# A change to a kernel

A Trainium2 kernel in raw Bass. Each change is traced through the code before it is run; then its result is given, and at the end why.

## The inputs

From the reference program:

~~~python
kernel_name = 'mk_macaron_d1_jaxref_r8_c8e35f'
_drawn_inputs = setup_inputs
def setup_inputs(seed: int=0):
    np.random.seed(seed)
    _w = jnp.asarray
    def _L0_attn_setup():
        import jax, jax.numpy as jnp
        import numpy as np
        DIM = 128
        def _circ_conv(x, key):
            D = x.shape[-1]
            return jnp.fft.irfft(jnp.fft.rfft(x, axis=-1) * jnp.fft.rfft(key), n=D, axis=-1)
        def _circ_corr(x, key):
            D = x.shape[-1]
            return jnp.fft.irfft(jnp.fft.rfft(x, axis=-1) * jnp.conj(jnp.fft.rfft(key)), n=D, axis=-1)
        key = jax.random.key(seed)
        k0, k1, k2 = jax.random.split(key, 3)
        B, T, D = (4, 256, DIM)
        x = jax.random.normal(k0, (B, T, D), dtype=jnp.float32)
        bind_key = jax.random.normal(k1, (D,), dtype=jnp.float32) * 0.02
        unbind_key = jax.random.normal(k2, (D,), dtype=jnp.float32) * 0.02
        gate = jnp.ones((1,), dtype=jnp.float32)
        decay = jnp.asarray(0.9, dtype=jnp.float32)
        return {'x': x, 'bind_key': bind_key, 'unbind_key': unbind_key, 'gate': gate, 'decay': decay}
    _L0_attn_in = _L0_attn_setup()
    def _L0_ffn_setup():
        import jax, jax.numpy as jnp
        import numpy as np
        B, T, C, H, E = (1, 32, 128, 256, 8)
        STD = 0.02
        key = jax.random.key(seed)
        ks = jax.random.split(key, 8)
        f32 = jnp.float32
        return {'x': jax.random.normal(ks[0], (B, T, C), f32), 'up': jax.random.normal(ks[1], (E, H, C), f32) * STD, 'gate': jax.random.normal(ks[2], (E, H, C), f32) * STD, 'down': jax.random.normal(ks[3], (E, C, H), f32) * STD, 'router': jax.random.normal(ks[4], (E, C), f32) * STD, 'w_up_s': jax.random.normal(ks[5], (H, C), f32) * STD, 'w_gate_s': jax.random.normal(ks[6], (H, C), f32) * STD, 'w_down_s': jax.random.normal(ks[7], (C, H), f32) * STD}
    _L0_ffn_in = _L0_ffn_setup()
    _d = {'L0_attn_x': _L0_attn_in['x'], 'L0_attn_bind_key': _L0_attn_in['bind_key'], 'L0_attn_unbind_key': _L0_attn_in['unbind_key'], 'L0_attn_gate': _L0_attn_in['gate'], 'L0_attn_decay': _L0_attn_in['decay'], 'L0_ffn_up': _L0_ffn_in['up'], 'L0_ffn_gate': _L0_ffn_in['gate'], 'L0_ffn_down': _L0_ffn_in['down'], 'L0_ffn_router': _L0_ffn_in['router'], 'L0_ffn_w_up_s': _L0_ffn_in['w_up_s'], 'L0_ffn_w_gate_s': _L0_ffn_in['w_gate_s'], 'L0_ffn_w_down_s': _L0_ffn_in['w_down_s']}
    _x0 = _d['L0_attn_x']
    _d['L0_attn_x'] = jax.random.normal(jax.random.fold_in(jax.random.key(seed), 1), (16, 256, 128), dtype=_x0.dtype)
    del _x0
    return _d
def setup_inputs(seed=0):
    import zlib
    import numpy as np
    out = dict(_drawn_inputs(seed))
    spreads = {}
    factors = {'L0_ffn_up': 8.0,
     'L0_ffn_gate': 8.0,
     'L0_ffn_down': 8.0,
     'L0_ffn_router': 8.0,
     'L0_ffn_w_up_s': 8.0,
     'L0_ffn_w_gate_s': 8.0,
     'L0_ffn_w_down_s': 8.0}
    for name, (base, spread) in spreads.items():
        noise = np.random.default_rng([zlib.crc32(name.encode()), seed]).standard_normal(out[name].shape)
        drawn = base * np.exp(spread * noise) if base else spread * noise
        out[name] = jnp.asarray(drawn.astype(out[name].dtype))
    for name, factor in factors.items():
        out[name] = (out[name] * factor).astype(out[name].dtype)
    return out
~~~

## The kernel

This version passes the check below. Parts that the changes do not touch are left out, as marked.

~~~python
from contextlib import ExitStack
import concourse.bass as bass
from concourse import mybir
ALU = mybir.AluOpType
ACT = mybir.ActivationFunctionType
AX = mybir.AxisListType
F32 = mybir.dt.float32
BF16 = mybir.dt.bfloat16
I32 = mybir.dt.int32
P = 128
C = 128
E = 8
SHARED = E
H = 256
HH = H // P
B, T = 16, 256
N = B * T
NT = N // P
TPG = 4
G = NT // TPG
GC = TPG * P
ROW = C + 4
CAP = N + P
# ... lines 24 to 30 stand in the diff
PAIRS = BU // 2
DUMP = N + E * P
EPS = 1e-05
# ... lines 34 to 42 stand in the diff
    return not isinstance(j, int) or j * BU + s + 3 < NBL
def with_blocks(eng, step):
    for s in range(BU):
        step(0, s)
    with eng.Fori(1, NB // BU) as j:
        for s in range(BU):
            step(j, s)
    for b in range(NB // BU * BU, NB):
        step(b // BU, b % BU, more=b + 1 < NB)
def build(nc, x_in, gu_in, dn_in, router_in, bind_in, unbind_in, gate_in, decay_in, out):
    x_dram = x_in.rearrange("b t c -> (b t) c").rearrange("(i p) c -> p i c", p=P)
    out_dram = out.rearrange("b t c -> (b t) c").rearrange("(i p) c -> p i c", p=P)
    dispatched = nc.dram_tensor("dispatched", [E * CAP, ROW], F32, kind="Internal")
    returned = nc.dram_tensor("returned", [DUMP * (E + 1), C], F32, kind="Internal")
    returned_tiles = returned[0:N, :].rearrange("(i p) c -> p i c", p=P)
    with ExitStack() as ctx:
        def sb(name, shape, dt=F32):
            return ctx.enter_context(nc.sbuf_tensor(name, shape, dt))
        def sem(name):
            return ctx.enter_context(nc.semaphore(name))
        gu = sb("gu", [P, E + 1, 2 * H])
        dn = sb("dn", [P, E + 1, HH, C])
        routerT = sb("routerT", [P, E])
        ident = sb("ident", [P, P])
        before = sb("before", [P, P], BF16)
        ones = sb("ones", [P, P], BF16)
        region = sb("region", [P, E], BF16)
        prefer = sb("prefer", [P, TPG * E])
# ... lines 71 to 76 stand in the diff
        pads = sb("pads", [P, E, ROW])
        hank_b = sb("hank_b", [P, P])
        hank_u = sb("hank_u", [P, P])
        mix = sb("mix", [P, C])
        gate = sb("gate", [P, 1])
        decay = sb("decay", [P, 2])
        keep = sb("keep", [P, GC])
        xres = sb("xres", [P, NT, C])
        xn = sb("xn", [P, NT, ROW])
        xa = sb("xa", [P, 2 * TPG, C])
        back = sb("back", [P, NT, C])
        xnT = sb("xnT", [P, 2, GC])
        scanned = sb("scanned", [P, 2, GC])
        st = {k: sb("st_" + k, [P, TPG, 6]) for k in "fa"}
# ... lines 91 to 93 left out
        scale = {k: sb("scale_" + k, [P, NT]) for k in "fa"}
# ... lines 95 to 105 left out
        blk = sb("blk", [P, E])
        blk_upto = sb("blk_upto", [P, E, E])
        blk_end = sb("blk_end", [P, E])
        last_blk = sb("last_blk", [P, 1])
        real_blk = sb("real_blk", [P, NBL])
        past = sb("past", [P, NBL, E])
# ... lines 112 to 118 stand in the diff
        tab_exp = sb("tab_exp", [P, LOADS + 1], I32)
        tab_row = sb("tab_row", [P, NBL], I32)
        sg = sb("sg", [P, HH, GC])
        hs = sb("hs", [P, 2, HH, GC])
        xs = sb("xs", [P, BU, ROW])
# ... lines 124 to 127 left out
        wgu = sb("wgu", [P, WR, 2 * H])
        wdn = sb("wdn", [P, WR, HH * C])
        ey = sb("ey", [P, BU, C])
        bank = [ctx.enter_context(nc.psum_tensor(f"bank{i}", [P, GC], F32)) for i in range(8)]
        tp = {"f": bank[0], "a": bank[1]}
        rt = bank[2]
        o_ps = bank[3]
# ... lines 135 to 137 left out
        table_const = sem("table_const")
        const_chain = sem("const_chain")
        x_in = [sem(f"x_in{i}") for i in range(len(X_LOADS))]
        small_in = sem("small_in")
        shared_in, experts_in = sem("shared_in"), sem("experts_in")
        tanh_done, setup, mix_raw = sem("tanh_done"), sem("setup"), sem("mix_raw")
        bn_done = {k: sem("bn_done_" + k) for k in "fa"}
        stats = {k: sem("stats_" + k) for k in "fa"}
        rstd_done = {k: sem("rstd_done_" + k) for k in "fa"}
        normed = {k: sem("normed_" + k) for k in "fa"}
        turned = {k: sem("turned_" + k) for k in "fa"}
# ... lines 149 to 156 left out
        down_done, half_done = sem("down_done"), sem("half_done")
        totals, tabs, pads_at = sem("totals"), sem("tabs"), sem("pads_at")
        table_ready, pad_sent = sem("table_ready"), sem("pad_sent")
        back_in = [sem(f"back_in{k}") for k in range(G)]
        x1_done, scan_done, mixed = sem("x1_done"), sem("scan_done"), sem("mixed")
# ... lines 162 to 166 left out
        blk_wgu, blk_wdn = sem("blk_wgu"), sem("blk_wdn")
        blk_gu, blk_silu, blk_mul = sem("blk_gu"), sem("blk_silu"), sem("blk_mul")
# ... lines 169 to 175 left out
        def tile(buf, i):
            return buf[:, bass.ds(i, 1), :].rearrange("p a c -> p (a c)")
        def by_tile(ap):
            return ap.rearrange("p (t e) -> p t e", t=TPG)
        def valid(k):
            return 0 <= k < G
        def is_int(j):
            return isinstance(j, int)
        def steps(body, lag, ahead):
            for k in range(-ahead, G + lag):
                body(k)
        def expert_of(digits, b):
            return digits >> 3 * ((b - FETCH) % BU) & E - 1
        def load_digits(eng, i):
            return eng.value_load(tab_exp[0:1, bass.ds(i, 1)], min_val=0, max_val=E ** BU - 1)
        def send_pads(eng, experts):
            for e in experts:
                row = eng.value_load(pad_row[0:1, e:e + 1], min_val=0, max_val=E * CAP - P)
                eng.dma_start(dispatched[bass.ds(row, P), :], pads[:, e, :]).then_inc(pad_sent, 16)
        def stand(eng):
            eng.nop(nofuse=True)
        def wait_pos(eng, s, value):
            if not (isinstance(value, int) and value <= 0):
                eng.wait_ge(s, value)
        @block.sync
        def _(sp):
            def load_x(i):
                lo, hi = X_LOADS[i]
                sp.dma_start(xres[:, lo * TPG:hi * TPG, :], x_dram[:, lo * TPG:hi * TPG, :]).then_inc(x_in[i], 16)
            load_x(0)
            load_x(1)
            sp.dma_start(routerT[:], router_in).then_inc(small_in, 16)
            sp.dma_start(gu[:, SHARED, :], gu_in[:, SHARED, :]).then_inc(shared_in, 16)
            sp.dma_start(dn[:, SHARED, :, :], dn_in[:, SHARED, :, :]).then_inc(shared_in, 16)
            load_x(2)
            for key, hank in ((bind_in, hank_b), (unbind_in, hank_u)):
                windows = bass.AP(key.tensor, 0, [[1, P], [1, P]])
                sp.dma_start(hank[:], windows).then_inc(small_in, 16)
            sp.dma_start(gate[:], gate_in.partition_broadcast(P)).then_inc(small_in, 16)
            sp.dma_start(decay[:, 0:1], decay_in.partition_broadcast(P)).then_inc(small_in, 16)
            load_x(3)
            sp.dma_start(gu[:, 0:E, :], gu_in[:, 0:E, :]).then_inc(experts_in, 16)
            sp.dma_start(dn[:, 0:E, :, :], dn_in[:, 0:E, :, :]).then_inc(experts_in, 16)
            def load_block(f, j, s):
                b = j * BU + s
                wait_pos(sp, blk_turn, f * (NBL // 2) + (j - 1) * PAIRS + s // 2 + 1)
                stand(sp)
                first_use = isinstance(j, int) and j == 0
                wait_pos(sp, blk_tok, f * NB if first_use else f * NB + b - BU + 1)
                stand(sp)
                row = sp.value_load(tab_row[0:1, bass.ds(b, 1)], min_val=0, max_val=E * CAP - P)
                sp.dma_start(xs[:, s, :], dispatched[bass.ds(row, P), :]).then_inc(blk_in[s], 16)
            sp.wait_ge(table_const, N_TABLE_CONST)
            for f in range(2):
                sp.wait_ge(pads_at, f + 1)
                send_pads(sp, range(0, PADS_SP))
                sp.wait_ge(table_ready, f + 1)
# ... lines 233 to 241 left out
                for k in range(G):
                    sp.dma_start(tiles(back, k), returned_tiles[:, k * TPG:(k + 1) * TPG, :]).then_inc(back_in[k], 16)
            sp.wait_ge(stored, 16 * G)
        @block.gpsimd
        def _(pool):
            chained = [0]
            small = dict(allow_small_or_imprecise_dtypes=True)
            def chain(ins):
                chained[0] += 1
                ins.then_inc(const_chain, 1)
                pool.wait_ge(const_chain, chained[0])
            chain(nc.gpsimd.memset(ident[:], 0.0))
            nc.gpsimd.affine_select(out=ident[:], in_=ident[:], compare_op=ALU.not_equal, fill=1.0, base=0,
                                    pattern=[[-1, P]], channel_multiplier=1).then_inc(const_made, 1)
# ... lines 256 to 258 left out
            nc.gpsimd.iota(xn[:, :, C:C + 1].bitcast(I32), [[P, NT], [0, 1]], base=0, channel_multiplier=1,
                           **small).then_inc(const_made, 1)
            last_row = pool.to_reg(E * CAP - 1)
            last_back = pool.to_reg(DUMP * (E + 1) - 1)
            def rstd(kind, n, k):
                s = rstd_done[kind]
                pool.wait_ge(stats[kind], n + 1)
                m, sc = tiles(mv[kind], k), cols(scale[kind], k)
                nc.gpsimd.tensor_tensor(var[kind][:], m[:, :, 1], eps[:], ALU.add).then_inc(s, 1)
                pool.wait_ge(s, n * RSTD_STEPS + 1)
                nc.gpsimd.tensor_tensor(sc, var[kind][:], minus_half[:], ALU.pow).then_inc(s, 1)
                pool.wait_ge(s, n * RSTD_STEPS + 2)
                nc.gpsimd.tensor_tensor(mr[kind][:], sc, m[:, :, 0], ALU.mult).then_inc(s, 1)
                if kind == "a":
                    nc.gpsimd.tensor_tensor(cols(scale_more, k), sc, minus_one[:], ALU.subtract)
                pool.wait_ge(s, n * RSTD_STEPS + 3)
                nc.gpsimd.tensor_tensor(cols(shift[kind], k), mr[kind][:], minus_one[:], ALU.mult).then_inc(s, 1)
            def scatter(f, k):
                pool.wait_ge(slotted, f * G + k + 1)
                for i in range(k * TPG, (k + 1) * TPG):
                    nc.gpsimd.indirect_dma_start(
                        dispatched[:, :], bass.IndirectOffsetOnAxis(slot[:, i:i + 1], 0),
                        xn[:, i, :], None, bounds_check=last_row).then_inc(sent, 16)
            def first_ffn(k):
                if valid(k + 2):
                    rstd("f", k + 2, k + 2)
# ... lines 285 to 292 stand in the diff
                    scatter(1, k)
            def experts(f):
                def tokens(j, s):
                    pool.wait_ge(blk_in[s], (f * LOADS + j + 1) * 16)
                    wait_pos(pool, blk_out[s], (f * slot_blocks(s) + j) * 16)
                    nc.gpsimd.tensor_tensor(token[:, s:s + 1], xs[:, s, C:C + 1].bitcast(I32),
                                            to_replica[:, bass.ds(j * BU + s, 1)], ALU.add).then_inc(blk_tok, 1)
                def send(j, s):
                    pool.wait_ge(blk_tok, f * NB + j * BU + s + 1)
                    pool.wait_ge(blk_y, f * NB + j * BU + s + 1)
                    stand(pool)
# ... lines 304 to 306 left out
                def step(j, s, more=True):
# ... lines 308 to 310 left out
                pool.wait_ge(table_ready, f + 1)
                tokens(0, 0)
                with_blocks(pool, step)
            pool.wait_ge(const_made, 4)
            first_ffn(-2)
            nc.gpsimd.memset(xn[:, :, C + 1:ROW], 0.0).then_inc(const_made, 1)
            chain(nc.gpsimd.memset(ones[:], 1.0))
            nc.gpsimd.affine_select(out=before[:], in_=ones[:], compare_op=ALU.is_gt, fill=0.0, base=0,
                                    pattern=[[1, P]], channel_multiplier=-1).then_inc(const_made, 1)
            nc.gpsimd.iota(by_tile(prefer[:]), [[0, TPG], [-1, E]], base=E, channel_multiplier=0,
                           **small).then_inc(const_made, 1)
            nc.gpsimd.iota(region[:], [[CAP // P, E]], base=0, channel_multiplier=0, **small).then_inc(const_made, 1)
            nc.gpsimd.memset(chosen[:, 0, TPG, :], 0.0).then_inc(const_made, 1)
            first_ffn(-1)
# ... lines 325 to 330 stand in the diff
            chain(nc.gpsimd.memset(upto[:], 1.0))
            nc.gpsimd.affine_select(out=upto[:], in_=upto[:], compare_op=ALU.is_ge, fill=0.0, base=0,
                                    pattern=[[1, E], [-1, E]], channel_multiplier=0).then_inc(table_const, 1)
            chain(nc.gpsimd.memset(pads[:], 0.0))
            nc.gpsimd.iota(pads[:, :, C:C + 1].bitcast(I32), [[P, E], [0, 1]], base=N, channel_multiplier=1,
                           **small).then_inc(table_const, 1)
# ... lines 337 to 343 stand in the diff
            def norm(kind, n, k, dst, at):
                act.wait_ge(rstd_done[kind], (n + 1) * RSTD_STEPS)
                for t in range(TPG):
                    i = k * TPG + t
                    last = nc.scalar.activation(dst[:, at * TPG + t, 0:C], xres[:, i, :], ACT.Identity,
                                                bias=shift[kind][:, i:i + 1], scale=scale[kind][:, i:i + 1])
                last.then_inc(normed[kind], 1)
            def add_self(k):
                act.wait_ge(normed["a"], k + 1)
                for i in range(k * TPG, (k + 1) * TPG):
                    last = nc.scalar.activation(xres[:, i, :], xres[:, i, :], ACT.Identity,
                                                bias=shift["a"][:, i:i + 1], scale=scale_more[:, i:i + 1])
                last.then_inc(selfed, 1)
            def evac_rows(n):
                act.wait_ge(turned["f"], n + 1)
                wait_pos(act, gu_done, (n - 1) * HH)
                nc.scalar.activation(xnT[:, n % 2, :], tp["f"][:], ACT.Copy).then_inc(xnT_ready, 1)
            def silu_half(n, h):
                act.wait_ge(gu_done, n * HH + h + 1)
                wait_pos(act, mult_done, (n - 1) * HH + h + 1)
                nc.scalar.activation(sg[:, h, :], g_ps[h][:], ACT.Silu).then_inc(silu_done, 1)
            def front(f, k):
                n = f * G + k
                if valid(k):
                    evac_rows(n)
                if f == 1 and valid(k + 2):
# ... lines 370 to 386 stand in the diff
                    n = j * BU + pair * 2 - 2
                    wait_pos(act, blk_gu, f * NB if isinstance(n, int) and n < 2 else f * NB + n)
                    nc.scalar.activation(xsT[:, pair % 2, :, :],
                                         bank[pair % 2][:, 0:2 * P].rearrange("p (s c) -> p s c", s=2),
                                         ACT.Copy).then_inc(blk_xT, 1)
                def silu(b, r):
                    act.wait_ge(blk_gu, f * NB + b + 1)
                    wait_pos(act, blk_mul, f * NB + b - 1)
                    nc.scalar.activation(eg[:, r, :], bank[4 + r][:, 0:H], ACT.Silu).then_inc(blk_silu, 1)
                def evac_y(j, s):
                    act.wait_ge(blk_dn, f * NB + j * BU + s + 1)
                    wait_pos(act, blk_out[s], 16 * (f * slot_blocks(s) + j))
                    nc.scalar.activation(ey[:, s, :], bank[2 + s % 2][:, 0:C], ACT.Copy).then_inc(blk_y, 1)
                def copy_down(b, r, e):
                    wait_pos(act, blk_dn, f * NB + b - WR + 1)
                    stand(act)
                    nc.scalar.activation(wdn[:, r, :], tile(dn[:].rearrange("p e h c -> p e (h c)"), e),
                                         ACT.Copy).then_inc(blk_wdn, 1)
                def step(j, s, more=True):
                    b = j * BU + s
                    if s == 0:
                        digits[0] = load_digits(act, j + 1)
# ... lines 409 to 414 left out
                    if not is_int(j) or b + FETCH < NB:
                        copy_down(b + FETCH, (s + FETCH) % WR, expert_of(digits[0], s + FETCH))
                    if s % 2 and ahead(j, s):
                        evac_pair(j + (s + 3) // BU, (s + 3) % BU // 2)
                wait_pos(act, blk_dn, f * NB)
                act.wait_ge(experts_in, 16 * 2)
                act.wait_ge(table_ready, f + 1)
                digits = [load_digits(act, 0)]
                for b in range(FETCH):
                    copy_down(b, b, expert_of(digits[0], b))
                evac_pair(0, 0)
# ... lines 426 to 436 stand in the diff
                act.dma_start(out_dram[:, k * TPG:(k + 1) * TPG, :], tiles(xres, k)).then_inc(stored, 16)
        @block.vector
        def _(dve):
# ... lines 440 to 448 stand in the diff
            def add_half(k, what, done):
                nc.vector.scalar_tensor_tensor(out=tiles(xres, k), in0=what, scalar=0.5, in1=tiles(xres, k),
                                               op0=ALU.mult, op1=ALU.add).then_inc(done, 1)
            def add_back(f, k, done):
                dve.wait_ge(back_in[k], 16 * (f + 1))
                add_half(k, tiles(back, k), done)
            def scan(k):
                dve.wait_ge(turned["a"], k + 1)
                wait_pos(dve, mixed, k - 1)
                nc.vector.tensor_tensor_scan(scanned[:, k % 2, :], keep[:], tp["a"][:], 0.0, ALU.mult,
                                             ALU.add).then_inc(scan_done, 1)
            def add_retrieved(k):
                dve.wait_ge(mixed, k + 1)
                dve.wait_ge(selfed, k + 1)
                nc.vector.tensor_tensor(tiles(xres, k), by_tile(o_ps[:]), tiles(xres, k), ALU.add).then_inc(x2_done, 1)
                dve.wait_ge(x2_done, k + 1)
            def mult(n, h):
                dve.wait_ge(silu_done, n * HH + h + 1)
                wait_pos(dve, down_done, n - 1)
                nc.vector.tensor_tensor(hs[:, n % 2, h, :], sg[:, h, :], u_ps[h][:], ALU.mult).then_inc(mult_done, 1)
# ... lines 469 to 483 stand in the diff
                link(nc.vector.tensor_reduce(first[:], cand[:], AX.X, ALU.max))
                link(nc.vector.tensor_tensor(one, pr, first[:].unsqueeze(2).to_broadcast([P, TPG, E]), ALU.is_equal))
# ... lines 486 to 507 stand in the diff
                    add_retrieved(k + 2)
# ... lines 509 to 529 stand in the diff
                if f == 0:
# ... lines 531 to 542 stand in the diff
                link(nc.vector.tensor_copy(blk[:], n_blk[:]))
                link(nc.vector.tensor_tensor(blk_upto[:], upto[:], blk[:].unsqueeze(1).to_broadcast([P, E, E]),
                                             ALU.mult))
                link(nc.vector.tensor_reduce(blk_end[:], blk_upto[:], AX.X, ALU.add))
                link(nc.vector.tensor_scalar(last_blk[:], blk_end[:, E - 1:E], -1.0, None, ALU.add))
# ... lines 548 to 578 stand in the diff
                        digits[0] = load_digits(dve, j + 1)
# ... lines 580 to 608 stand in the diff
        @block.tensor
        def _(pe):
            def turn(kind, n, src, at, free):
                pe.wait_ge(normed[kind], n + 1)
                wait_pos(pe, free, n)
                for t in range(TPG):
                    last = nc.tensor.transpose(tp[kind][:, t * P:(t + 1) * P], src[:, at * TPG + t, 0:C], ident[:])
                last.then_inc(turned[kind], 1)
            def gate_up(n, h):
                pe.wait_ge(xnT_ready, n + 1)
                wait_pos(pe, mult_done, (n - 1) * HH + h + 1)
                for ps, at in ((g_ps[h], h * P), (u_ps[h], H + h * P)):
                    last = nc.tensor.matmul(ps[:], gu[:, SHARED, at:at + P], xnT[:, n % 2, :], start=True, stop=True)
                last.then_inc(gu_done, 1)
            def down(n):
                pe.wait_ge(mult_done, (n + 1) * HH)
                for t in range(TPG):
                    for h in range(HH):
                        last = nc.tensor.matmul(o_ps[:, t * C:(t + 1) * C], hs[:, n % 2, h, t * P:(t + 1) * P],
                                                dn[:, SHARED, h, :], start=(h == 0), stop=(h == HH - 1))
                last.then_inc(down_done, 1)
            def front(f, k):
                n, q = f * G + k, k % 2
                if valid(k):
# ... lines 633 to 640 stand in the diff
                    for t in range(TPG):
# ... lines 642 to 647 stand in the diff
                    pe.wait_ge(route, n * ROUTE_STEPS + ROUTE_STEPS - 1)
                    if k == G - 1:
                        count_all()
                    ranks = by_tile(rt[:, RANK])
                    nc.tensor.matmul(ranks, before[:], chosen[:, q, 0:TPG, :], start=True, stop=False)
                    for t in range(TPG - 1):
                        nc.tensor.matmul(ranks[:, t + 1:TPG, :], ones[:],
                                         chosen[:, q, t:t + 1, :].to_broadcast([P, TPG - 1 - t, E]),
                                         start=False, stop=False)
                    nc.tensor.matmul(ranks, ones[:], chosen[:, q, TPG:TPG + 1, :].to_broadcast([P, TPG, E]),
# ... lines 658 to 677 stand in the diff
            def experts(f):
                def turn_pair(j, pair):
                    n = f * LOADS * PAIRS + j * PAIRS + pair
                    wait_pos(pe, blk_xT, n - 1)
                    for s in (2 * pair, 2 * pair + 1):
                        pe.wait_ge(blk_in[s], (f * LOADS + j + 1) * 16)
                        last = nc.tensor.transpose(bank[pair % 2][:, s % 2 * P:(s % 2 + 1) * P], xs[:, s, 0:C],
                                                   ident[:])
                    last.then_inc(blk_turn, 1)
                def gate_up_block(j, s):
                    b = j * BU + s
                    pe.wait_ge(blk_xT, f * LOADS * PAIRS + j * PAIRS + s // 2 + 1)
                    pe.wait_ge(blk_wgu, f * NB + b + 1)
                    wait_pos(pe, blk_mul, f * NB + b - 1)
                    for i in range(2 * HH):
                        last = nc.tensor.matmul(bank[4 + s % 2][:, i * P:(i + 1) * P],
                                                wgu[:, s % WR, i * P:(i + 1) * P], xsT[:, s // 2 % 2, s % 2, :],
                                                start=True, stop=True)
                    last.then_inc(blk_gu, 1)
                def down_block(b, s):
                    pe.wait_ge(blk_mul, f * NB + b + 1)
                    pe.wait_ge(blk_wdn, f * NB + b + 1)
                    wait_pos(pe, blk_y, f * NB + b - 1)
                    for h in range(HH):
                        last = nc.tensor.matmul(bank[2 + s % 2][:, 0:C], eh[:, s % 2, h * P:(h + 1) * P],
                                                wdn[:, s % WR, h * C:(h + 1) * C],
                                                start=(h == 0), stop=(h == HH - 1))
                    last.then_inc(blk_dn, 1)
                def step(j, s, more=True):
# ... lines 707 to 713 left out
                pe.wait_ge(table_ready, f + 1)
                turn_pair(0, 0)
                pe.wait_ge(half_done, (f + 1) * G)
                gate_up_block(0, 0)
                with_blocks(pe, step)
            pe.wait_ge(const_made, N_CONST)
            pe.wait_ge(small_in, 16 * 5)
            nc.tensor.matmul(tp["a"][:, 0:C], hank_u[:], hank_b[:], start=True, stop=True).then_inc(mix_raw, 1)
            pe.wait_ge(shared_in, 16 * 2)
            steps(lambda k: front(0, k), 2, 0)
# ... lines 724 to 730 stand in the diff
    import numpy as np
    import concourse.bacc as bacc
    from concourse.bass_utils import run_bass_kernel_spmd
    def a(x):
        return np.asarray(x)
    gates = np.concatenate([a(L0_ffn_gate), a(L0_ffn_w_gate_s)[None]], 0)
    ups = np.concatenate([a(L0_ffn_up), a(L0_ffn_w_up_s)[None]], 0)
    gu = np.concatenate([gates, ups], 1).transpose(2, 0, 1)
    downs = np.concatenate([a(L0_ffn_down), a(L0_ffn_w_down_s)[None]], 0)
    dn = downs.reshape(E + 1, C, HH, P).transpose(3, 0, 2, 1)
    arrays = {
        "x": a(L0_attn_x),
        "gu": gu,
        "dn": dn,
        "router": a(L0_ffn_router).T,
        "bind": np.concatenate([a(L0_attn_bind_key)] * 2),
        "unbind": np.concatenate([a(L0_attn_unbind_key)] * 2),
        "gate": a(L0_attn_gate).reshape(1),
        "decay": a(L0_attn_decay).reshape(1),
# ... lines 750 to 752 left out
    ins = [nc.dram_tensor("in_" + name, v.shape, mybir.dt.from_np(v.dtype), kind="ExternalInput").ap()
           for name, v in arrays.items()]
    out = nc.dram_tensor("out", (B, T, C), F32, kind="ExternalOutput").ap()
    build(nc, *ins, out)
    r = run_bass_kernel_spmd(nc, [{"in_" + name: v for name, v in arrays.items()}], core_ids=[0])
    return r.results[0]["out"]
~~~

## The check

Each version is built for the chip and then run in the instruction-level simulator with its race detector on. The run must end, and the outputs must be finite and agree with the reference within bounds. A version can fail by a data race, a semaphore race, a deadlock, NaN or inf, wrong values, a read of memory that it has not written, or a refusal by the build. The simulator fills memory that was never written with NaN and refuses most reads of bytes that still belong to an earlier tile. The race detector takes semaphore waits and drains, with what follows from them, as order. Queue order serves between TensorE's matmuls and transposes, except in the row-tile case below; on another engine it does not order a compute instruction's write after an earlier compute instruction's read, whatever the distance. It also counts as data races, when nothing orders them, two engines on one PSUM bank and 32-partition quadrant, reads included; two matmuls from different row tiles of one tiling mode into one bank and quadrant; and two Pool instructions in which different Q7 cores both read or both write the same 16 partitions, the cores being counted from each operand's start partition. A wait on an engine's compute instruction covers its earlier compute instructions. Most reads of SBUF or PSUM bytes last written under another tensor's name are refused, padding included.

## Change 1, to the kernel above

~~~diff
--- before.py
+++ after.py
@@ -24,7 +24,7 @@
 X_LOADS = ((0, 1), (1, 2), (2, 4), (4, G))
 NB = NT + E - 1
 NBL = NB + 1
-PADS_SP = 6
+PADS_SP = 5
 WR = 4
 FETCH = 3
 BU = 8
@@ -34,9 +34,9 @@
 LOADS = NBL // BU
 ROUTE_STEPS = 7
 RSTD_STEPS = 4
-TAB_STEPS = 17
+TAB_STEPS = 15
 N_CONST = 10
-N_TABLE_CONST = 5 + BU
+N_TABLE_CONST = 6 + BU
 def slot_blocks(s):
     return len(range(s, NB, BU))
 def ahead(j, s):
@@ -71,6 +71,7 @@
         pad_base = sb("pad_base", [P, E])
         upto = sb("upto", [P, E, E])
         block_no = sb("block_no", [P, NBL])
+        block_dump = sb("block_dump", [P, NBL])
         minus_half = sb("minus_half", [P, TPG])
         minus_one = sb("minus_one", [P, TPG])
         eps = sb("eps", [P, TPG])
@@ -112,7 +113,7 @@
         past_n = sb("past_n", [P, NBL, E])
         blk_exp = sb("blk_exp", [P, (LOADS + 1) * BU])
         blk_from = sb("blk_from", [P, NBL])
-        extra = sb("extra", [P, NBL])
+        unused = sb("unused", [P, E])
         to_replica = sb("to_replica", [P, NBL], I32)
         digit = sb("digit", [P, BU])
         packed = sb("packed", [P, LOADS + 1, BU])
@@ -285,8 +286,8 @@
                 if valid(k):
                     scatter(0, k)
             def middle(k):
-                if valid(k + 3):
-                    rstd("a", k + 3, k + 3)
+                if valid(k + 4):
+                    rstd("a", k + 4, k + 4)
                 if valid(k + 2):
                     rstd("f", G + k + 2, k + 2)
                 if valid(k):
@@ -325,6 +326,7 @@
             first_ffn(0)
             nc.gpsimd.iota(pad_base[:], [[CAP, E]], base=0, channel_multiplier=0, **small).then_inc(table_const, 1)
             nc.gpsimd.iota(block_no[:], [[1, NBL]], base=0, channel_multiplier=0, **small).then_inc(table_const, 1)
+            nc.gpsimd.iota(block_dump[:], [[DUMP, NBL]], base=0, channel_multiplier=0, **small).then_inc(table_const, 1)
             nc.gpsimd.memset(blk_exp[:], 0.0).then_inc(table_const, 1)
             for u in range(BU):
                 nc.gpsimd.memset(digit[:, u:u + 1], float(E ** u)).then_inc(table_const, 1)
@@ -337,7 +339,7 @@
             for k in range(1, G):
                 first_ffn(k)
             experts(0)
-            steps(middle, 0, 3)
+            steps(middle, 0, 4)
             experts(1)
         @block.scalar
         def _(act):
@@ -370,17 +372,16 @@
                     add_self(k + 2)
                 if valid(k + 1):
                     norm("f", n + 1, k + 1, xn, k + 1)
-                for h in range(HH):
-                    if valid(k - 1):
-                        silu_half(n - 1, h)
+                if valid(k - 1):
+                    silu_half(n - 1, 0)
+                if f == 1 and valid(k + 3):
+                    wait_pos(act, turned["a"], k + 2)
+                    norm("a", k + 3, k + 3, xa, (k + 3) % 2)
+                if valid(k - 1):
+                    silu_half(n - 1, 1)
                 if k == G - 1:
                     act.wait_ge(pads_at, f + 1)
                     send_pads(act, range(PADS_SP, E))
-            def middle(k):
-                front(1, k)
-                if valid(k + 3):
-                    wait_pos(act, turned["a"], k + 2)
-                    norm("a", k + 3, k + 3, xa, (k + 3) % 2)
             def experts(f):
                 def evac_pair(j, pair):
                     act.wait_ge(blk_turn, f * LOADS * PAIRS + j * PAIRS + pair + 1)
@@ -426,11 +427,14 @@
                 silu(0, 0)
                 with_blocks(act, step)
                 evac_y((NB - 1) // BU, (NB - 1) % BU)
-            steps(lambda k: front(0, k), 1, 1)
-            act.wait_ge(small_in, 16 * 5)
-            nc.scalar.activation(decay[:, 1:2], decay[:, 0:1], ACT.Tanh, scale=0.5).then_inc(tanh_done, 1)
+            def first_ffn(k):
+                front(0, k)
+                if k == 0:
+                    act.wait_ge(small_in, 16 * 5)
+                    nc.scalar.activation(decay[:, 1:2], decay[:, 0:1], ACT.Tanh, scale=0.5).then_inc(tanh_done, 1)
+            steps(first_ffn, 1, 1)
             experts(0)
-            steps(middle, 1, 3)
+            steps(lambda k: front(1, k), 1, 3)
             experts(1)
             for k in range(G):
                 act.wait_ge(x3_done, k + 1)
@@ -440,9 +444,12 @@
             def stats_of(kind, n, k):
                 wait_pos(dve, stats[kind], n)
                 for t in range(TPG):
-                    last = nc.vector.bn_stats(st[kind][:, t, :], xres[:, k * TPG + t, :])
-                last.then_inc(bn_done[kind], 1)
-                dve.wait_ge(bn_done[kind], n + 1)
+                    moments(kind, k, t)
+                aggregate(kind, n, k)
+            def moments(kind, k, t):
+                nc.vector.bn_stats(st[kind][:, t, :], xres[:, k * TPG + t, :]).then_inc(bn_done[kind], 1)
+            def aggregate(kind, n, k):
+                dve.wait_ge(bn_done[kind], (n + 1) * TPG)
                 for t in range(TPG):
                     last = nc.vector.bn_aggr(mv[kind][:, k * TPG + t, :], st[kind][:, t, :])
                 last.then_inc(stats[kind], 1)
@@ -469,15 +476,19 @@
             def add_shared(n, k):
                 dve.wait_ge(down_done, n + 1)
                 add_half(k, by_tile(o_ps[:]), half_done)
-            def choose(n, q):
+            def choose(n, q, kind, m, k):
                 step = [0]
                 def link(ins):
                     step[0] += 1
                     ins.then_inc(route, 1)
+                    if valid(k) and step[0] <= TPG:
+                        moments(kind, k, step[0] - 1)
                     dve.wait_ge(route, n * ROUTE_STEPS + step[0])
                 lg, pr, one = by_tile(rt[:, LOG]), by_tile(prefer[:]), chosen[:, q, 0:TPG, :]
                 dve.wait_ge(logits, n + 1)
                 wait_pos(dve, route, n * ROUTE_STEPS)
+                if valid(k):
+                    wait_pos(dve, stats[kind], m)
                 link(nc.vector.tensor_reduce(top[:], lg, AX.X, ALU.max))
                 link(nc.vector.tensor_tensor(cand[:], lg, top[:].unsqueeze(2).to_broadcast([P, TPG, E]), ALU.is_ge))
                 link(nc.vector.tensor_tensor(cand[:], cand[:], pr, ALU.mult))
@@ -486,22 +497,28 @@
                 with nc.allow_low_precision("whole numbers up to NT"):
                     nc.vector.tensor_reduce(chosen[:, 1 - q, TPG, :], chosen[:, q, :, :].rearrange("p t e -> p e t"),
                                             AX.X, ALU.add).then_inc(route, 1)
+                if valid(k):
+                    aggregate(kind, m, k)
             def place_rows(n, k, q):
                 dve.wait_ge(ranked, n + 1)
                 wait_pos(dve, slotted, n)
                 nc.vector.tensor_tensor(place[:], by_tile(rt[:, RANK]), chosen[:, q, 0:TPG, :],
                                         ALU.mult).then_inc(route, 1)
+                if valid(k - 1):
+                    mult(n - 1, 1)
                 dve.wait_ge(route, (n + 1) * ROUTE_STEPS)
                 with nc.allow_low_precision("whole numbers"):
                     nc.vector.tensor_reduce(cols(slot, k), place[:], AX.X, ALU.add).then_inc(slotted, 1)
             def front(f, k):
                 n, q = f * G + k, k % 2
-                if f == 0 and valid(k + 2):
-                    load = [i for i, (lo, hi) in enumerate(X_LOADS) if lo <= k + 2 < hi][0]
+                kind, later = ("f", k + 2) if f == 0 else ("a", k + 4)
+                if f == 0 and valid(later):
+                    load = [i for i, (lo, hi) in enumerate(X_LOADS) if lo <= later < hi][0]
                     dve.wait_ge(x_in[load], 16)
-                    stats_of("f", n + 2, k + 2)
-                if valid(k):
-                    choose(n, q)
+                if valid(k):
+                    choose(n, q, kind, later, later)
+                elif valid(later):
+                    stats_of(kind, later, later)
                 if valid(k - 1):
                     mult(n - 1, 0)
                 if f == 1 and valid(k + 2):
@@ -509,21 +526,24 @@
                     stats_of("f", n + 2, k + 2)
                 if valid(k):
                     place_rows(n, k, q)
-                if valid(k - 1):
+                elif valid(k - 1):
                     mult(n - 1, 1)
                 if k == G - 1:
                     pads_behind(f)
+                if k == G + 1:
+                    first_weights(f)
                 if valid(k - 2):
                     add_shared(n - 2, k - 2)
                 if k == G - 1:
-                    tables(f)
+                    block_experts()
+                if k == G:
+                    tables()
             def middle(k):
-                if valid(k + 3):
-                    add_back(0, k + 3, x1_done)
-                    dve.wait_ge(x1_done, k + 4)
-                    stats_of("a", k + 3, k + 3)
                 if valid(k + 2):
                     scan(k + 2)
+                if valid(k + 4):
+                    add_back(0, k + 4, x1_done)
+                    dve.wait_ge(x1_done, k + 5)
                 front(1, k)
             def pads_behind(f):
                 dve.wait_ge(totals, f + 1)
@@ -531,12 +551,12 @@
                     dve.wait_ge(table_const, N_TABLE_CONST)
                 wait_pos(dve, table_ready, f)
                 nc.vector.tensor_tensor(pad_row[:], rt[:, TOT], pad_base[:], ALU.add).then_inc(pads_at, 1)
-            def tables(f):
-                step = [0]
-                def link(ins):
-                    step[0] += 1
-                    ins.then_inc(tabs, 1)
-                    dve.wait_ge(tabs, f * TAB_STEPS + step[0])
+            tab_steps = [0]
+            def link(ins):
+                tab_steps[0] += 1
+                ins.then_inc(tabs, 1)
+                dve.wait_ge(tabs, tab_steps[0])
+            def block_experts():
                 tot = rt[:, TOT]
                 link(nc.vector.tensor_scalar(n_up[:], tot, float(P - 1), None, ALU.add))
                 link(nc.vector.tensor_scalar(n_blk[:], n_up[:], P.bit_length() - 1, None, ALU.logical_shift_right))
@@ -548,31 +568,37 @@
                 link(nc.vector.tensor_scalar(real_blk[:], block_no[:], last_blk[:], None, ALU.min))
                 link(nc.vector.tensor_tensor(past[:], real_blk[:].unsqueeze(2).to_broadcast([P, NBL, E]),
                                              blk_end[:].unsqueeze(1).to_broadcast([P, NBL, E]), ALU.is_ge))
-                exps = blk_exp[:, BU - FETCH:BU - FETCH + NBL]
-                link(nc.vector.tensor_reduce(exps, past[:], AX.X, ALU.add))
-                link(nc.vector.tensor_tensor(past_n[:], past[:], blk[:].unsqueeze(1).to_broadcast([P, NBL, E]),
+                link(nc.vector.tensor_reduce(blk_exp[:, BU - FETCH:BU - FETCH + NBL], past[:], AX.X, ALU.add))
+                link(nc.vector.tensor_scalar(unused[:], blk[:], float(-P), float(CAP), ALU.mult, ALU.add))
+            def tables():
+                link(nc.vector.tensor_tensor(past_n[:], past[:], unused[:].unsqueeze(1).to_broadcast([P, NBL, E]),
                                              ALU.mult))
                 link(nc.vector.tensor_reduce(blk_from[:], past_n[:], AX.X, ALU.add))
-                link(nc.vector.tensor_tensor(blk_from[:], real_blk[:], blk_from[:], ALU.subtract))
-                link(nc.vector.tensor_scalar(blk_from[:], blk_from[:], float(P), None, ALU.mult))
-                link(nc.vector.tensor_tensor(extra[:], block_no[:], real_blk[:], ALU.subtract))
-                link(nc.vector.tensor_scalar(to_replica[:], extra[:], float(DUMP), None, ALU.mult))
+                link(nc.vector.scalar_tensor_tensor(out=to_replica[:], in0=real_blk[:], scalar=float(-DUMP),
+                                                    in1=block_dump[:], op0=ALU.mult, op1=ALU.add))
                 link(nc.vector.tensor_tensor(packed[:], blk_exp[:].rearrange("p (j s) -> p j s", s=BU),
                                              digit[:].unsqueeze(1).to_broadcast([P, LOADS + 1, BU]), ALU.mult))
                 with nc.allow_low_precision("whole numbers below 2 ** 24"):
                     link(nc.vector.tensor_reduce(tab_exp[:], packed[:], AX.X, ALU.add))
-                nc.vector.scalar_tensor_tensor(out=tab_row[:], in0=exps, scalar=float(CAP), in1=blk_from[:],
+                nc.vector.scalar_tensor_tensor(out=tab_row[:], in0=real_blk[:], scalar=float(P), in1=blk_from[:],
                                                op0=ALU.mult, op1=ALU.add).then_inc(table_ready, 1)
+            def copy_up(f, b, r, e):
+                wait_pos(dve, blk_gu, f * NB + b - WR + 1)
+                stand(dve)
+                nc.vector.tensor_copy(wgu[:, r, :], tile(gu, e)).then_inc(blk_wgu, 1)
+            def first_weights(f):
+                wait_pos(dve, blk_gu, f * NB)
+                dve.wait_ge(experts_in, 16 * 2)
+                dve.wait_ge(table_ready, f + 1)
+                digits = load_digits(dve, 0)
+                for b in range(FETCH):
+                    copy_up(f, b, b, expert_of(digits, b))
             def experts(f):
                 def mul(b, r):
                     dve.wait_ge(blk_silu, f * NB + b + 1)
                     wait_pos(dve, blk_dn, f * NB + b - 1)
                     nc.vector.tensor_tensor(eh[:, r, :], eg[:, r, :], bank[4 + r][:, H:2 * H],
                                             ALU.mult).then_inc(blk_mul, 1)
-                def copy_up(b, r, e):
-                    wait_pos(dve, blk_gu, f * NB + b - WR + 1)
-                    stand(dve)
-                    nc.vector.tensor_copy(wgu[:, r, :], tile(gu, e)).then_inc(blk_wgu, 1)
                 def step(j, s, more=True):
                     b = j * BU + s
                     if s == 0:
@@ -580,29 +606,29 @@
                     if more:
                         mul(b + 1, (s + 1) % 2)
                     if not is_int(j) or b + FETCH < NB:
-                        copy_up(b + FETCH, (s + FETCH) % WR, expert_of(digits[0], s + FETCH))
-                wait_pos(dve, blk_gu, f * NB)
-                dve.wait_ge(experts_in, 16 * 2)
-                dve.wait_ge(table_ready, f + 1)
-                digits = [load_digits(dve, 0)]
-                for b in range(FETCH):
-                    copy_up(b, b, expert_of(digits[0], b))
+                        copy_up(f, b + FETCH, (s + FETCH) % WR, expert_of(digits[0], s + FETCH))
+                digits = [None]
                 mul(0, 0)
                 with_blocks(dve, step)
-            steps(lambda k: front(0, k), 2, 2)
-            dve.wait_ge(mix_raw, 1)
-            nc.vector.tensor_scalar(mix[:], tp["a"][:, 0:C], gate[:], None, ALU.mult).then_inc(setup, 1)
-            dve.wait_ge(tanh_done, 1)
-            nc.vector.tensor_scalar(decay[:, 0:1], decay[:, 1:2], 0.5, 0.5, ALU.mult, ALU.add).then_inc(setup, 1)
-            nc.vector.memset(keep[:], 1.0).then_inc(setup, 1)
+            def prepare_attention():
+                dve.wait_ge(mix_raw, 1)
+                nc.vector.tensor_scalar(mix[:], tp["a"][:, 0:C], gate[:], None, ALU.mult).then_inc(setup, 1)
+                dve.wait_ge(tanh_done, 1)
+                nc.vector.tensor_scalar(decay[:, 0:1], decay[:, 1:2], 0.5, 0.5, ALU.mult, ALU.add).then_inc(setup, 1)
+                nc.vector.memset(keep[:], 1.0).then_inc(setup, 1)
+                dve.wait_ge(setup, 3)
+                nc.vector.tensor_scalar(keep[:], keep[:], decay[:, 0:1], None, ALU.mult).then_inc(setup, 1)
+                dve.wait_ge(setup, 4)
+                nc.vector.memset(keep[:].rearrange("p (b t) -> p b t", t=T)[:, :, 0], 0.0).then_inc(setup, 1)
+                dve.wait_ge(setup, 5)
+            def first_ffn(k):
+                front(0, k)
+                if k == 0:
+                    prepare_attention()
+            steps(first_ffn, 2, 2)
             nc.vector.memset(chosen[:, 0, TPG, :], 0.0).then_inc(setup, 1)
-            dve.wait_ge(setup, 4)
-            nc.vector.tensor_scalar(keep[:], keep[:], decay[:, 0:1], None, ALU.mult).then_inc(setup, 1)
-            dve.wait_ge(setup, 5)
-            nc.vector.memset(keep[:].rearrange("p (b t) -> p b t", t=T)[:, :, 0], 0.0).then_inc(setup, 1)
-            dve.wait_ge(setup, 6)
             experts(0)
-            steps(middle, 2, 3)
+            steps(middle, 2, 4)
             experts(1)
             for k in range(G):
                 add_back(1, k, x3_done)
@@ -633,8 +659,6 @@
                     turn("f", n, xn, k, xnT_ready)
                 if valid(k - 1):
                     gate_up(n - 1, 0)
-                if f == 1 and valid(k + 2):
-                    turn("a", k + 2, xa, q, scan_done)
                 if valid(k):
                     pe.wait_ge(xnT_ready, n + 1)
                     wait_pos(pe, route, n * ROUTE_STEPS)
@@ -642,6 +666,14 @@
                         last = nc.tensor.matmul(rt[:, t * E:(t + 1) * E], xnT[:, q, t * P:(t + 1) * P], routerT[:],
                                                 start=True, stop=True)
                     last.then_inc(logits, 1)
+                if f == 1 and valid(k + 2):
+                    pe.wait_ge(scan_done, k + 3)
+                    if valid(k - 3):
+                        pe.wait_ge(half_done, n - 2)
+                    for t in range(TPG):
+                        last = nc.tensor.matmul(o_ps[:, t * C:(t + 1) * C], scanned[:, q, t * P:(t + 1) * P],
+                                                mix[:], start=True, stop=True)
+                    last.then_inc(mixed, 1)
                 if valid(k - 1):
                     gate_up(n - 1, 1)
                 if valid(k):
@@ -658,20 +690,14 @@
                                      start=False, stop=False)
                     nc.tensor.matmul(ranks, ones[:], region[:].unsqueeze(1).to_broadcast([P, TPG, E]),
                                      start=False, stop=True).then_inc(ranked, 1)
-                if f == 1 and valid(k + 2):
-                    pe.wait_ge(scan_done, k + 3)
-                    if valid(k - 3):
-                        pe.wait_ge(half_done, n - 2)
-                    for t in range(TPG):
-                        last = nc.tensor.matmul(o_ps[:, t * C:(t + 1) * C], scanned[:, q, t * P:(t + 1) * P],
-                                                mix[:], start=True, stop=True)
-                    last.then_inc(mixed, 1)
                 if valid(k - 2):
                     if f == 1 and valid(k + 2):
                         pe.wait_ge(x2_done, k + 3)
                     else:
                         wait_pos(pe, half_done, n - 2)
                     down(n - 2)
+                if f == 1 and valid(k + 3):
+                    turn("a", k + 3, xa, 1 - q, scan_done)
             def count_all():
                 nc.tensor.matmul(rt[:, TOT], ones[:], chosen[:, G % 2, TPG, :], start=True,
                                  stop=True).then_inc(totals, 1)
@@ -724,7 +750,7 @@
             pe.wait_ge(setup, 1)
             experts(0)
             pe.wait_ge(setup, 6)
-            steps(lambda k: front(1, k), 2, 2)
+            steps(lambda k: front(1, k), 2, 3)
             experts(1)
 def kernel(L0_attn_x, L0_attn_bind_key, L0_attn_unbind_key, L0_attn_gate, L0_attn_decay, L0_ffn_up, L0_ffn_gate,
            L0_ffn_down, L0_ffn_router, L0_ffn_w_up_s, L0_ffn_w_gate_s, L0_ffn_w_down_s):
~~~

### Trace

1. Hunks in order:
- `PADS_SP` becomes 5, `TAB_STEPS` 15, `N_TABLE_CONST` 6 + BU.
- `block_dump` [P, 40] is added and `unused` [P, 8] replaces `extra`.
- Pool: `rstd("a")` moves to k+4, and a new iota fills `block_dump`.
- Act: the "a" norm (`xa`, `turned["a"]`) goes between the silu halves; the Tanh moves to k == 0.
- DVE: `moments`/`aggregate` (`st`, `bn_done`) are threaded through `choose`; `mult(n-1,1)` goes into `place_rows`; `scan` leads `middle`; the table splits into `block_experts` and `tables`; `first_weights` fills `wgu` early; `prepare_attention` renumbers `setup`.
- PE: the mix matmul (bank 3) moves up; `turn("a")` (bank 1) becomes k+3 at the end; the range starts at -3.

2. Constants. NT=32, G=8, NB=39, NBL=40, LOADS=5, CAP=4224, DUMP=5120. `table_const` increments: `pad_base`, `block_no`, `block_dump`, `blk_exp`, 8 digits, `upto`, `pads` iota = 14 = 6+8. `setup`: mix 1, decay 2, keep 3, keep times decay 4, zeroed keep 5, chosen 6; PE's waits for 1 and 6 still name the mix and the last one. Table links: `n_up`, `n_blk`, `blk`, `blk_upto`, `blk_end`, `last_blk`, `real_blk`, `past`, exps, `unused` = 10, then `past_n`, `blk_from`, `to_replica`, `packed`, `tab_exp` = 15. The running `tab_steps` waits at 1..15, then 16..30. `choose` has five links plus the reduce, and `place` makes 7.

3. Are the table values the same? `blk_from` is now the sum over passed experts of CAP - P*blk, and adding `P*real_blk` gives exp*CAP + P*(real - passed blocks), the old row. `to_replica` = DUMP*block - DUMP*real, the old extra*DUMP. The largest `block_dump` is 39*5120 = 199680, exact in fp32. `block_dump` is written by Pool under its own name; DVE waits `table_const` 14 in `pads_behind(0)` before `tables()`. `unused` is written in `block_experts` with a wait in `link`. All of these are SBUF operands starting at partition 0.

4. `moments` in `choose`. The links with step 1..4 each issue one bn_stats, so `bn_done` rises by 4 per group and `aggregate` waits (m+1)*4. Kind "f" in pass 1 uses m = 8.., expecting 36, after pass 0 left 32. Can `st` be overwritten while an older bn_aggr reads it? `wait_pos(dve, stats[kind], m)` precedes the first link. Are the xres tiles ready? Pass 0 waits `x_in[load]`; pass 1 waits `x1_done` k+5 before `front`. At k=4..7 of pass 1 `later` is invalid and nothing is issued. At k=-4..-1 the `elif` calls `stats_of`, covering a 0..3; k=0..3 cover 4..7. In pass 0, k=-2,-1 cover 0,1 and k=0..5 cover 2..7.

5. Pass 1 start by hand. DVE k=-4: x1(0), stats a0; Pool -4 makes rstd a0; Act -3 norms a0 into xa 0; PE -3 turns xa slot `1 - q` = 0. DVE -2: `scan(0)` waits `turned["a"]` 1, which is met. PE -2: waits `scan_done` 1, mixes scanned slot 0, then turns a1 (slot 1), needing `scan_done` 1 and Act -2's norm. Act -2: `add_self(0)`. DVE -2: `add_retrieved(0)`, stats f8. Pool -2: rstd f8. Act -1: norm f8, then a2 after `turned["a"]` >= 1. No cycle.

6. Middle trip k=3, n=11. DVE: `scan(5)` needs turn a5 from PE k=2; x1(7); `choose(11)` needs PE logits 12, behind turn f11 and `gate_up(10,0)`, which needs `mult(9,0)` from DVE k=2. PE mix(5) waits `scan_done` 6, given before `choose`, and `half_done` 9 from DVE k=2. `gate_up(10,1)` needs `mult(9,1)`, done. Ranks follow `choose`. DVE: `mult(10,0)`, `add_retrieved(5)`, stats f13, place, then `mult(10,1)`, waiting for Act's second half. Act's norm a6 before that half needs rstd a6, which Pool makes in `middle(2)` from stats a6 at DVE k=2. `down(9)` waits `x2_done` 6, which is earlier on DVE. Turn a6 waits norm a6 and `scan_done` 6. It closes.

7. Bank 3 when no `down` lies between two mixes (k=-1: mix(1) after mix(0)). Could mix(1) overwrite bank 3 before `add_retrieved(0)` reads it? PE waits only `scan_done` 2, but DVE issues `scan(1)` in `middle(-1)`, after `dve.wait_ge(x2_done, 1)` in the preceding `front`. That wait orders the read. From k=3 on, `half_done` covers `add_shared`.

8. Bank 1. The mix_raw result is read by DVE at k=0; PE's next write there is in `experts(0)`, after `pe.wait_ge(setup, 1)`. In pass 1, turn a(k+3) waits `scan_done` k+3, so `scan(k+2)` has read it. Turn a0 skips that wait, but `normed["a"]` comes from Act after its `evac_pair` reads.

9. The `chosen[:, 0, TPG, :]` memset lost its DVE wait (setup 6). Is DVE's read in `choose(8,0)` stale? `x1_done` waits on later DVE instructions cover it, and logits 9 comes from PE after its wait for setup 6. For the write, `totals` and `ranked` were already waited on, so PE's readers are finished. The keep chain has waits 3, 4 and 5, so each read-after-write is held.

10. `prepare_attention` at DVE k=0 waits `mix_raw` (issued before PE's steps) and `tanh_done`. Act reaches Tanh after evac(0) and norm f1; stats f1 came from DVE k=-1. It needs nothing from DVE after k=0. Pool's `first_ffn(0)` needs stats f2 and slotted 1, both given before `prepare_attention`.

11. `first_weights` at k=9. `tables()` ran at k=8, so `table_ready` f+1 comes. In pass 1 `blk_gu` 39 means PE has finished reading `wgu`. Expert digits: block 0 sits at position 5 of load 0 and `(0-3) % 8` = 5. Later, `step` at s=0 loads j+1 before any use, so `digits = [None]` is never consumed. PE gates on `blk_wgu` counts, still 3 before the loop. `add_shared(n-2,7)` follows and feeds `half_done`; nothing in `first_weights` waits for it. Rewriting `tab_exp`, `tab_row` and `to_replica` in pass 1 follows `back_in`, behind all pass-0 block work.

12. `mult(n-1,1)` inside `place_rows`: it waits `down_done` n-2, PE's previous iteration, so hs slot reuse is safe. k=0 skips it, k=8 takes the `elif`. The `place` read still waits for `route` (n+1)*7. `xa`: norm a(k+3) waits `turned["a"]` k+2, which covers tile k+1 of the same slot.

13. Pads: SP sends 0..4 and Act 5..7, eight in all; the collecting wait for `pad_sent` is left out, and the total is unchanged. Space grows by 160 - 128 = 32 bytes.

14. No fault emerges. The riskiest access is mix(1) onto bank 3 while `add_retrieved(0)` may read, closed by `dve.wait_ge(x2_done, k + 1)` standing before the next `scan`. Next comes the cross-engine cycle through `mult(n-1,1)`, closed by rstd a(k+3) being made one iteration earlier. The forecast is that the version passes.

Verdict before the run: it passes the check (chance of passing: 88 in 100).

### Result

The version passed the check.

## Why change 1 passed

A near version failed with a data race:

~~~text
RaceCondition: Single-core race (core 0)
READ(decay) without proper synchronization with prior op WRITE(decay) that updates small_in to 80, but this READ only waited on small_in >= 0. The prior op is SDMA packets on HWDGE queue of SP (qSPDynamicHW) engines 0,1,2,3,4,5,6,7,8,9,10,11,12,13,14,15 (#9 on engine 0).
Prior Instruction I-61 :  SP DMACopy out=[dt.float32@decay_set:[[2, 128], [1, 1]]] in=[dt.float32@in_decay_set:[[0, 128], [1, 1]]] queue=qSPDynamicHW mode=Copy oob_is_err=True cce_op=AluOpType.bypass single_packet=False ant_dge_precooked=True  update:S[small_in]+=16
[cut]
~~~

From that version to this one:

~~~diff
--- before.py
+++ after.py
@@ -432,5 +432,5 @@
                 if k == 0:
                     act.wait_ge(small_in, 16 * 5)
-                nc.scalar.activation(decay[:, 1:2], decay[:, 0:1], ACT.Tanh, scale=0.5).then_inc(tanh_done, 1)
+                    nc.scalar.activation(decay[:, 1:2], decay[:, 0:1], ACT.Tanh, scale=0.5).then_inc(tanh_done, 1)
             steps(first_ffn, 1, 1)
             experts(0)
~~~

The fragile move is the Tanh that produces `decay[:, 1:2]`. It now sits inside the scalar engine's `first_ffn`, which `steps(first_ffn, 1, 1)` calls ten times, for k = -1 to 8. Its input `decay[:, 0:1]` comes from the fifth DMA counted on `small_in` (routerT, two hank loads, gate, decay). The Trainium skill's DMA page states that only the full 16 of a DMA means its data has landed, so all five need 80. `act.wait_ge(small_in, 16 * 5)` asks for that, and the passing version puts both the wait and the activation under `if k == 0:`.

In the near version the activation stood outside the `if`. At k = -1 it ran with no wait, which matches the message: READ(decay) "only waited on small_in >= 0" against the DMA that updates `small_in` to 80. The message as shown does not print the reader, but the Tanh is the only instruction that differs between the two versions, and it reads `decay[:, 0:1]`, the column that the printed DMA writes. The rule is the detector's: a compute instruction's read of what a DMA on SP's queue writes needs a wait that covers the write.

The repeated calls would also have raised `tanh_done` ten times, so `dve.wait_ge(tanh_done, 1)` in `prepare_attention` could be met by the unguarded first Tanh (not run as a separate fault). Now one Tanh feeds that wait, and DVE's write of `decay[:, 0:1]` follows it.

On a chip. No chip run of this version is shown, and a pass in the simulator leaves that open.

The trace in hindsight. The forecast was right. Step 10 comes nearest to the deciding place: it puts the Tanh at k == 0 and shows that it needs nothing from DVE after k=0, which closes the deadlock. It never quotes `act.wait_ge(small_in, 16 * 5)`, the line that orders the Tanh behind the decay load, so the risk shown by the near version was left unexamined. Step 13 rests partly on a left-out `pad_sent` wait. The pass settles, for the simulator only, the doubts over bank 3 in step 7, the `mult` cycle in step 6 and that wait.

To carry over. When a one-time instruction moves into a function called for every k, check that it and its semaphore wait are under the same condition, and that the first call cannot issue it before the DMA count it needs.
